# A change to a kernel

A Trainium2 kernel in raw Bass. Each change is traced through the code before it is run; then its result is given, and at the end why.

## The inputs

The reference program's inputs, by name, type and shape:

~~~text
x: float32 [16, 64, 512]
ctx_4096: float32 [16, 64, 512]
mask_1x1xSxS2_ff0: float32 [1, 1, 64, 64]
L0_xattn_Wq: float32 [512, 4096]
L0_xattn_Wk: float32 [512, 512]
L0_xattn_Wv: float32 [512, 512]
L0_xattn_Wo: float32 [4096, 512]
L0_ffn_base_W: float32 [512, 512]
L0_ffn_gate_W: float32 [28, 512]
L0_ffn_lora_A: float32 [28, 8, 512]
L0_ffn_lora_B: float32 [28, 512, 8]
L1_xattn_Wq: float32 [4096, 512]
L1_xattn_Wk: float32 [1024, 512]
L1_xattn_Wv: float32 [1024, 512]
L1_xattn_Wo: float32 [512, 4096]
L1_xattn_q_norm_w: float32 [128]
L1_xattn_k_norm_w: float32 [128]
L1_ffn_W_base: float32 [512, 512]
L1_ffn_gate_W: float32 [8, 512]
L1_ffn_A: float32 [8, 8, 512]
L1_ffn_B: float32 [8, 512, 8]
L2_ffn_router_w: float32 [4, 512]
L2_ffn_A: float32 [4, 16, 512]
L2_ffn_B: float32 [4, 512, 16]
L3_xattn_Wq_w: float32 [512, 512]
L3_xattn_Wq_b: float32 [512]
L3_xattn_Wk_w: float32 [512, 512]
L3_xattn_Wk_b: float32 [512]
L3_xattn_fn_w: float32 [512]
L3_xattn_qn_w: float32 [512]
L3_xattn_kn_w: float32 [512]
L3_ffn_weight: float32 [512, 512]
L3_ffn_bias: float32 [512]
L3_ffn_centroids: float32 [64, 512]
L3_ffn_assignments: int32 [512]
~~~

## The kernel

This version passes the check below. Parts that the changes do not touch are left out, as marked.

~~~python
import concourse.bass as bass
from concourse import mybir
P = 128
B, S, D = 16, 64, 512
TOK = B * S
NT = TOK // P
KT = D // P
HD = 128
HQ = 4
NHG = 32 // HQ
STEPS = NHG * NT
TEMPERATURE, THRESHOLD = 0.1, 0.01
# ... lines 13 to 15 left out
HI, LO = 0, 1
# ... lines 17 to 20 left out
        self.done = done
# ... lines 22 to 36 left out
    def res(self, m):
        return self.base % m
# ... lines 39 to 43 left out
        yield Step(t, n, done=done)
def need(eng, sem, value):
    if isinstance(value, int) and value <= 0:
        return
    eng.wait_ge(sem, value)
# ... lines 49 to 55 left out
def build(nc, io):
    f32, f32r, i32, u32 = mybir.dt.float32, mybir.dt.float32r, mybir.dt.int32, mybir.dt.uint32
    ALU, ACT, AX = mybir.AluOpType, mybir.ActivationFunctionType, mybir.AxisListType
    sb = lambda name, shape, dt=f32: nc.alloc_sbuf_tensor(name, [P, *shape], dt)
    ps = lambda name, shape: nc.alloc_psum_tensor(name, [P, *shape], f32)
    x = sb("x_res", [NT, D])
    hT = sb("hT", [2, KT, NT, 4, S], f32r)
    wq = sb("wq", [2, KT, D], f32r)
# ... lines 64 to 66 left out
    stage_o = sb("stage_o", [KT, D])
# ... lines 68 to 74 left out
    q_sb = sb("q_sb", [D])
# ... lines 76 to 89 left out
    nmr = sb("nmr", [NT])
    rstd = sb("rstd", [NT])
# ... lines 92 to 98 left out
    rms = sb("rms", [2, 5])
# ... lines 100 to 102 left out
    wide = sb("wide", [D])
# ... lines 104 to 118 left out
    psQ, psKV, psY = (ps(n, [D]) for n in ("psQ", "psKV", "psY"))
    psTP = ps("psTP", [2, D])
    psT, psP = psTP[:, 0], psTP[:, 1]
# ... lines 122 to 124 left out
    ld = Sems(nc, "ld")
    A = Sems(nc, "attn")
    ln_even, ln_odd = Sems(nc, "ln_even"), Sems(nc, "ln_odd")
    LNS = [ln_even, ln_odd, ln_even, ln_odd, Sems(nc, "ln_l2"), ln_odd, ln_even, ln_odd]
    out_done = nc.alloc_semaphore("out_done")
    FS = Sems(nc, "ffn")
    M, N3, C3 = Sems(nc, "m2"), Sems(nc, "a3"), Sems(nc, "c3")
# ... lines 132 to 134 left out
        return sum(other is LNS[ln] for other in LNS[:ln]) * NT + n
# ... lines 136 to 147 left out
    FF = [Ffn(0, 1, 28, 8, True, 2.0, 10, 34), Ffn(1, 3, 8, 8, True, 2.0, 28, 67), Ffn(2, 5, 4, 16, False, 4.0, 31, 67)]
    WQ_DENSE = [8, 17]
    class Attn:
# ... lines 151 to 168 left out
        scale = HD ** -0.5
# ... lines 170 to 223 left out
    def ln_bank(ln, n):
        if ln == 0 and n in (0, 3, 5):
            return psY
        if ln == 1:
            return psKV if n < 3 else psT
        if ln in (3, 7):
            return psT if n >= 4 and ln != 7 else psP
        if ln == 2 and (n == NT - 1 or n % 2 == 0):
            return psP if n == NT - 1 else psE
        if ln == 6:
            return psE if n == 0 else psKT if n == 1 else psT if n < 6 else psP
        return {0: psP, 5: psQ}.get(ln, psT)
    def gate_bank(f, n):
        return psS if f.index == 2 else psQ
    def ring3(n):
        return (psKV, psS, psY)[n % 3]
    eT = kT1[:].rearrange("p a h c -> p (a h c)").rearrange("p (h k c) -> p h k c", h=2, k=KT)
    q_e = qT[:].rearrange("p h b g t -> p h (b g t)")
# ... lines 242 to 272 left out
    junk_q = [wide[:, h * HD:(h + 1) * HD] for h in range(HQ)]
# ... lines 274 to 282 left out
    def kept(n):
        return stage_o[:, n] if n < 4 else stage_kv[:, n - 4] if n < 6 else stage_q[:, n - 6]
# ... lines 285 to 287 left out
    def dense_bank(n):
        return psQ if n in (5, 7) else psKV
    def k_bank(n):
        return psE if n < 4 else psKV[:]
    def kT_bank(n):
        return psKT if n < 4 else psT
# ... lines 294 to 300 stand in the diff
        return hT[:, hl, k, :, 0] if wq1_in_context(load) else wq[:, hl, k].rearrange("p (n t) -> p n t", n=NT)
    def q_bank(st):
        return psY if st.t == 1 else psQ
    def wo_ready(st):
        return st.div(8) * 4 + 34
# ... lines 306 to 312 left out
    def _(sp):
# ... lines 314 to 327 left out
        sp.dma_start(stage_o[:], io["ctxT"][0]).then_inc(ld["ctx_in"], 16)
# ... lines 329 to 335 left out
        for half in range(2):
            sp.wait_ge(ld["ctx_lo"], half * 2 + 2)
            sp.wait_ge(ld["ctx_lo_v"], half * 2 + 2)
            if half == 0:
                sp.dma_start(stage_o[:], io["ctxT"][1]).then_inc(ld["ctx_in"], 16)
        sp.dma_start(stage_o[:], io["wo0"][0]).then_inc(ld["wo_in"], 16)
        with sp.Fori(0, 3) as kv:
            load_wq(io["wq0"][kv * 2 + 1], kv * 2 + 1)
            load("wkv", stage_kv[:], io["wkv0"][kv + 1], kv * 2 + 2)
            load("wo", stage_o[:], io["wo0"][kv * 2 + 1], kv * 8 + 4)
            load_wq(io["wq0"][kv * 2 + 2], kv * 2 + 2)
            load("wo", stage_o[:], io["wo0"][kv * 2 + 2], kv * 8 + 8)
        load_wq(io["wq0"][7], 7)
        load("wo", stage_o[:], io["wo0"][7], 28)
        load("wkv", stage_kv[:, :, 0:504], io["ga0"], 8)
        load_wq(io["base0"], 8)
        load("wo", stage_o[0:112, 0:2], io["b0"], 32)
        load("wkv", stage_kv[:], io["wkv1"][0], 10)
        load_wq(io["wq1"][0], 9)
        load("wo", stage_o[:], io["wo1"][0], 34)
        for hg in range(1, NHG + 1):
# ... lines 357 to 361 left out
            if hg < NHG:
                sp.dma_start(stage_kv[:], io["wkv1"][hg]).then_inc(ld["wkv_in"], 16)
                load("wo", stage_o[:], io["wo1"][hg], hg * 4 + 34)
            else:
                sp.dma_start(stage_kv[:, :, 0:144], io["ga1"]).then_inc(ld["wkv_in"], 16)
                load("wo", stage_o[:, 0:1], io["b1"], 66)
        sp.wait_ge(A["squares"], 2 * STEPS)
        for what, r in (("bq3", bias_row["q"]), ("bias3", bias_row["o"])):
            for at in (r, r + 32):
                sp.dma_start(wide[at:at + 1], io[what]).then_inc(ld["vec_in"], 16)
# ... lines 372 to 374 left out
        for n in range(NT):
            if n == 1:
                load("wo", stage_o[:], io["wk3"], 67)
# ... lines 378 to 386 left out
        for j, what in enumerate(("kn3", "qn3")):
            sp.dma_start(stage_o[:, j], row_of(what)).then_inc(ld["fn_in"], 16)
# ... lines 389 to 392 left out
        sp.dma_start(stage_o[:], io["wq3"]).then_inc(ld["wo_in"], 16)
        sp.wait_ge(LNS[5]["tr"], ln_at(5, NT))
        sp.dma_start(xn[:, 1], row_of("fn_w")).then_inc(ld["fn_in"], 16)
        sp.wait_ge(ld["wq_lo"], 40)
        sp.dma_start(stage_o[:], io["w3"]).then_inc(ld["wo_in"], 16)
# ... lines 398 to 401 left out
        sp.dma_start(q_sb[0:64].bitcast(i32), io["asg"].to_broadcast([64, D])).then_inc(ld["asg_in"], 16)
# ... lines 403 to 407 left out
    def _(pool):
# ... lines 409 to 414 left out
        def low(what, dst, stage, hi_count, done=None):
            pool.wait_ge(ld[what + "_hi"], hi_count)
            g.tensor_tensor(dst[LO], stage, dst[HI].bitcast(f32), ALU.subtract).then_inc(ld[done or what + "_lo"], 1)
        def low_ctx(half):
            for k in range(2):
                low("ctx", (ctx_part(HI, k, half), ctx_part(LO, k, half)),
                    stage_o[:, k].rearrange("p (n b t) -> p n b t", n=4, b=2), half * 4 + k + 1)
# ... lines 422 to 424 left out
        def ln_rstd(ln, n):
            pool.wait_ge(LNS[ln]["var"], ln_at(ln, n + 1))
            scale = 1.0 / D ** 3 if ln in (5, 6) else 1.0
            g.tensor_scalar(var_eps[:, n:n + 1], mv[:, n, 1:2], scale, LN_EPS, ALU.mult, ALU.add).then_inc(var_eps_ready, 1)
            eps_added[0] += 1
            pool.wait_ge(var_eps_ready, eps_added[0])
            g.tensor_tensor(rstd[:, n:n + 1], var_eps[:, n:n + 1], minus_half[:, 0:1],
                            ALU.pow).then_inc(LNS[ln]["rstd"], 1)
        def ln_norm(ln, n):
            s = LNS[ln]
            pool.wait_ge(s["rstd"], ln_at(ln, n + 1))
            need(pool, s["tr"], ln_at(ln, n))
            g.tensor_scalar(xn[:, xn_slot(ln, n)], x[:, n], mv[:, n, 0:1], rstd[:, n:n + 1], ALU.subtract,
# ... lines 438 to 451 left out
        def low_wq(load, stage=stage_q):
            for k in range(2):
                low("wq", halves(wq, k), stage[:, k], load * 4 + (k + 1))
        def low_wq0(load):
            low_wq(load)
            low("wq", halves(wq, 2), stage_q[:, 2], load * 4 + 3, "wq_lo_v")
        def low_wo(count, n=KT):
            for k in range(n):
                low("wo", halves(wo, k), stage_o[:, k], count + k + 1)
        def low_wq1(load, k):
            low("wq", (wq_slice(load, HI, k), wq_slice(load, LO, k)), by_eight(stage_q[:, k]), load * 4 + k + 1,
# ... lines 463 to 477 left out
        low_wo(0)
        with pool.Fori(0, 3) as kv:
            low_wq0(kv * 2 + 1)
            low_wo(kv * 8 + 4)
            low_wkv(kv * 2 + 2)
            low_wq0(kv * 2 + 2)
            low_wo(kv * 8 + 8)
        low_wq0(7)
        low_wo(28)
        def low_b(f, count):
            for j in range(f.parts):
                low("wo", (b_rows(f, HI, j), b_rows(f, LO, j)), by_eight(stage_o[0:f.b_rows, j]), count + j + 1)
        for n in range(NT):
# ... lines 491 to 497 stand in the diff
        def power(what, n, col):
            pool.wait_ge(N3["ms_" + what], n + 1)
            g.tensor_tensor(small[:, col + 1:col + 2], small[:, col:col + 1], minus_half[:, 0:1],
                            ALU.pow).then_inc(N3["pw_" + what], 1)
        for n in range(NT):
            ln_rstd(2, n)
            if 2 <= n < 6:
# ... lines 505 to 510 stand in the diff
                ln_rstd(3, t.t - LN_SLOT)
            if t.exists:
                first = HQ if t.t == 2 else 0
                if first:
                    pool.wait_ge(s["ms"], rms_at(t.t) - 1)
                    pool.wait_ge(s["k_read"], t.t + L1.kv_done - 1)
                    g.tensor_tensor(rms[:, t.res(2), 0:first], ms_eps[:, t.res(2), 0:first], minus_half[:, 0:first],
                                    ALU.pow).then_inc(s["rms"], 1)
                pool.wait_ge(s["ms"], rms_at(t.t))
                need(pool, s["k_read"], t.t + L1.kv_done - 1)
                g.tensor_tensor(rms[:, t.res(2), first:5], ms_eps[:, t.res(2), first:5], minus_half[:, first:5],
# ... lines 522 to 528 stand in the diff
            if t.res(8) == 7 and t.exists:
                if t.static and t.t == STEPS - 1:
# ... lines 531 to 538 stand in the diff
        for n in range(5, NT):
            ln_rstd(3, n)
        def scale_wk(k):
            if k == 1:
                pool.wait_ge(ld["wo_in"], 19 * 16)
                pool.wait_ge(ld["small"], 80)
            g.tensor_scalar(stage_o[:, k], stage_o[:, k], fnc[:, k:k + 1], None, ALU.mult).then_inc(N3["wk_scaled"], 1)
        def low_wk(k):
            low("wo", halves(wo, k), stage_o[:, k], 67 + (k or KT))
        def ln_nmr(ln, n, before):
            pool.wait_ge(LNS[ln]["rstd"], ln_at(ln, n + 1))
            pool.wait_ge(before, n + 1 if ln == 5 else ln_at(5, n + 1))
            g.tensor_scalar(nmr[:, n:n + 1], mv[:, n, 0:1], rstd[:, n:n + 1], -1.0 / D, ALU.mult,
                            ALU.mult).then_inc(M[f"nmr{ln}"], 1)
        def middle_step(t):
# ... lines 554 to 560 left out
            if 0 <= t - 3 < NT:
                ln_rstd(5, t - 3)
                ln_nmr(5, t - 3, M["q_exp"])
            if 0 <= e - 2 < NT:
                ln_rstd(6, e - 2)
                ln_nmr(6, e - 2, LNS[5]["xn"])
            if 0 <= t - 1 < NT:
                pool.wait_ge(M["q_hi"], t)
# ... lines 569 to 576 stand in the diff
        for n in range(NT):
            ln_rstd(4, n)
            pool.wait_ge(LNS[4]["rstd"], ln_at(4, n + 1))
            g.tensor_scalar(nmr[:, n:n + 1], mv[:, n, 0:1], rstd[:, n:n + 1], -1.0, ALU.mult,
                            ALU.mult).then_inc(M["nmr"], 1)
# ... lines 582 to 596 left out
        for p in range(NT + 2):
# ... lines 598 to 606 left out
            if 1 <= p < 5:
                power("k", p + 3, 4)
                low("wo", (w3(HI, p - 1), w3(LO, p - 1)), stage_o[:, p - 1], 71 + p)
            if 0 <= a < NT:
                f_lo(a)
            if 0 <= b < NT:
                ln_rstd(7, b)
                pool.wait_ge(LNS[7]["rstd"], ln_at(7, b + 1))
                pool.wait_ge(LNS[6]["xn"], ln_at(6, NT))
                g.tensor_scalar(nmr[:, b:b + 1], mv[:, b, 0:1], rstd[:, b:b + 1], -1.0, ALU.mult,
                                ALU.mult).then_inc(M["nmr7"], 1)
    @block.tensor
    def _(pe):
        mm, tr = nc.tensor.matmul, nc.tensor.transpose
        def wq_split(load, k, both=False):
# ... lines 622 to 629 left out
        def gate_product(f, t):
            s, done = FS, f.done
# ... lines 632 to 643 left out
        def dense_product(f, t):
            s, done = FS, f.done
# ... lines 646 to 656 left out
        def attention(a, next_ln):
            s, keys = A, a.keys
            def scores(u):
                if a.index == 1 and u.t == 0:
                    pe.wait_ge(FS["x_add"], NT)
# ... lines 662 to 708 left out
            def kv_proj(st):
                if st.static and st.t == 0 and a.index == 1:
                    pe.wait_ge(setup["ctxT"], 8)
                    pe.wait_ge(FS["x_add"], NT - 1)
# ... lines 713 to 790 left out
            f = FF[a.index]
            for t in steps(pe, STEPS, a.unroll, a.lead, a.done):
                t1, t2, t3 = t.back(1), t.back(2), t.back(3)
                if a.rms:
# ... lines 795 to 798 left out
                    if t.exists:
                        if t.t == 0:
                            experts(FF[0], NT - 1)
# ... lines 802 to 857 left out
            last, before = Step(STEPS - 1, STEPS, done=a.done), Step(STEPS - 2, STEPS, done=a.done)
# ... lines 859 to 864 left out
            ln_transpose(next_ln, 5, lambda: ln_bank_free(next_ln, 5, last))
            gate_product(f, 1)
            out_proj(last, 0, 4)
            ln_transpose(next_ln, 6, lambda: ln_bank_free(next_ln, 6, last))
        def hidden_transpose(f, n):
# ... lines 870 to 876 stand in the diff
            i.then_inc(s["hid_tr"], 1)
        def experts(f, n):
            s = FS
            pe.wait_ge(s["hidT_lo"], f.done + n + 1)
# ... lines 881 to 884 left out
            for j in range(f.parts):
                passes = ((HI, HI), (HI, LO)) if f.stacked else PASSES
                for i, (hl, wl) in enumerate(passes):
                    if f.dense:
                        out, rows = by_eight(ring3(n)[:]), b_rows(f, wl, j)
                    else:
                        out, rows = halves_of(psKV[:]), b2_rows(wl)
# ... lines 892 to 894 left out
        def ffn_step(f, next_ln, t):
            s, done = FS, f.done
# ... lines 897 to 908 left out
            if t < NT:
                if t > 1:
# ... lines 911 to 913 left out
                    if t == 2:
                        pe.wait_ge(A["x_add"], (f.index + 1) * STEPS)
# ... lines 916 to 948 left out
        def value_product(u):
            pe.wait_ge(M["q_lo"], u + 1)
            pe.wait_ge(M["kvs_lo"], u + 1)
            need(pe, M["y"], u)
            if u == 0:
                pe.wait_ge(FS["hidT_lo"], 2 * NT)
            for c in range(KT):
                q_of = lambda hl: q_e[:, hl, c * P:(c + 1) * P]
# ... lines 957 to 960 left out
        def norm6_transpose(n):
            def free():
# ... lines 963 to 969 left out
                    pe.wait_ge(LNS[6]["lo"], ln_at(6, n))
                if n == 6:
                    pe.wait_ge(FS["hidT_lo"], 3 * NT)
            ln_transpose(6, n, free)
# ... lines 974 to 981 stand in the diff
                    if t == 4:
                        pe.wait_ge(FS["hid"], 2 * NT)
                    need(pe, LNS[5]["lo"], ln_at(5, t - 4))
                ln_transpose(5, t - 4, free)
# ... lines 986 to 991 left out
            if 0 <= e - 1 < NT:
                experts(f, e - 1)
            if 0 <= n - 1 < NT:
                if n == 1:
# ... lines 996 to 1001 stand in the diff
            if t + 1 < NT:
                ctx_transpose(t + 1)
            if 0 <= n < NT:
                if n == 0:
# ... lines 1006 to 1008 left out
            if 0 <= t - 2 < NT:
# ... lines 1010 to 1012 left out
                if u == 0:
                    pe.wait_ge(FS["x_add"], 2 * NT - 2)
# ... lines 1015 to 1019 left out
        def cross_attention(next_ln):
# ... lines 1021 to 1030 left out
            def q_transpose(n):
                pe.wait_ge(s["q_sb"], n + 1)
# ... lines 1033 to 1036 left out
                for k in range(KT):
                    i = tr(psT[:, k * P:(k + 1) * P], q_sb[:, k * P:(k + 1) * P], ident[:])
                i.then_inc(s["q_tr"], 1)
            def q_proj(n, b):
# ... lines 1041 to 1045 left out
                for k in range(KT):
                    if n == 0:
                        pe.wait_ge(ld["wq_lo"], 36 + k + 1)
                    for i, (xl, wl) in enumerate(PASSES):
                        mm(psQ[:], lat(xl, k, n), wq[:, wl, k, :], start=k == 0 and i == 0, stop=False)
# ... lines 1051 to 1066 left out
            def similarity(n):
                pe.wait_ge(LNS[next_ln]["lo"], ln_at(next_ln, n + 1))
                if n == 0:
                    pe.wait_ge(ld["wkv_lo"], 33)
                    pe.wait_ge(FS["hid"], 3 * NT)
# ... lines 1072 to 1099 left out
            for p in range(NT):
# ... lines 1101 to 1124 left out
                if p < 4:
                    if p == 0:
                        pe.wait_ge(FS["x_add"], 3 * NT)
# ... lines 1128 to 1192 left out
    def _(act):
        copy = lambda o, i: nc.scalar.activation(o, i, ACT.Copy)
        def ln_hi(ln, n):
            s = LNS[ln]
            act.wait_ge(s["tr"], ln_at(ln, n + 1))
            copy(lat_all(HI, n), slices(ln_bank(ln, n))).then_inc(s["hi"], 1)
        def high(what, dst, stage, in_count):
            act.wait_ge(ld[what + "_in"], in_count)
            copy(dst, stage).then_inc(ld[what + "_hi"], 1)
        def first_wq(k):
            act.wait_ge(ld[f"slot{k}"], 16)
            copy(wq[:, HI, k], stage_q[:, k]).then_inc(ld["wq_hi"], 1)
# ... lines 1205 to 1222 left out
        def hidden_hi(f, n):
            s = FS
            act.wait_ge(s["hid_tr"], f.done + n + 1)
            need(act, s["experts"], f.done + n)
            copy(hidT(f, n)[0:f.rows, HI, 0:f.parts],
                 hid_bank(f, n)[0:f.rows].rearrange("p (j t) -> p j t", t=P)).then_inc(s["hidT_hi"], 1)
        def gate_exp(f, t):
            act.wait_ge(FS["top"], f.done + t + 1)
            nc.scalar.activation(small[:, 1:2], top[:, 0:1], ACT.Exp, bias=top[:, 1:2], scale=-1.0).then_inc(FS["exp"], 1)
        def attention(a, next_ln):
# ... lines 1233 to 1248 left out
            def scores_lo(u):
                act.wait_ge(s["scores"], u.c + 1)
                need(act, s["exp"], u.c)
                copy(two_by_two(wide), score_parts(LO)).then_inc(s["s_lo"], 1)
            def exps(u):
# ... lines 1254 to 1256 left out
                for j in range(4):
                    at = slice(j * keys, (j + 1) * keys)
                    if a.rms:
                        e = nc.scalar.activation(prob[:, at], s_sb[:, at], ACT.Exp,
                                                 bias=neg_mx[:, j:j + 1], scale=1.0, accum_out=sums[:, j:j + 1])
                    else:
                        e = nc.scalar.activation(prob[:, at], wide[:, at], ACT.Exp,
                                                 bias=neg_mx[:, j:j + 1], scale=a.scale,
                                                 accum_out=sums[:, j:j + 1])
                e.then_inc(s["exp"], 1)
            def unit_hi(k):
                act.wait_ge(s["q_units"], k.t + 1)
                need(act, s["scores"], k.t - 2 + k.res(2))
                copy(unit_in(HI, k), unit_out(k)).then_inc(s["qT_hi"], 1)
            def qT_hi(st):
                act.wait_ge(s["q_tr"], st.t + 1)
                need(act, s["scores"], st.c)
                copy(qT[:, HI], heads(psT[:])).then_inc(s["qT_hi"], 1)
            def kT_hi(st):
                act.wait_ge(s["k_tr"], a.kv_n(st) + 1)
                if a.rms:
                    nc.scalar.activation(a.kT[:, st.res(a.ring), HI], psKV[:, 0:HD], ACT.Identity,
                                         scale=wqk[:, 2:3]).then_inc(s["kT_hi"], 1)
                    return
                copy(a.kT[:, st.res(a.ring), HI], psKV[:, 0:2 * keys]).then_inc(s["kT_hi"], 1)
            def kv_read(st):
                act.wait_ge(s["kv"], a.kv_n(st) + 1)
                need(act, s["k_tr"], a.kv_n(st))
                if a.rms:
# ... lines 1286 to 1289 left out
                    copy(a.v[rows_of(1), st.res(a.ring), 1], psKV[rows_of(1), HD:2 * HD]).then_inc(s["v_hi"], 1)
                    return
                kv = psKV[:].rearrange("p (b c) -> p b c", b=2)
                copy(k_sb[:].rearrange("p (b c) -> p b c", b=2), kv[:, :, 0:HD]).then_inc(s["k_read"], 1)
                copy(a.v[:, st.res(a.ring), HI].rearrange("p (b c) -> p b c", b=2), kv[:, :, HD:256]).then_inc(s["v_hi"], 1)
# ... lines 1295 to 1299 left out
            def pT_hi(u):
                act.wait_ge(s["p_tr"], u.c + 1)
                need(act, s["pv"], u.c)
                if a.rms:
                    copy(p_stack(0, HI)[rows_of(0)], psP[rows_of(0), 0:256])
                    copy(p_stack(1, HI)[rows_of(1)], psP[rows_of(1), 0:256]).then_inc(s["pT_hi"], 1)
# ... lines 1306 to 1310 left out
                copy(pT[:, HI, 0:4 * keys], psP[:, 0:4 * keys]).then_inc(s["pT_hi"], 1)
# ... lines 1312 to 1320 left out
            for t in steps(act, STEPS, a.unroll, a.lead, a.done):
# ... lines 1322 to 1336 left out
                if not a.rms and t.t == STEPS - 1:
                    act.wait_ge(s["q_units"], STEPS)
# ... lines 1339 to 1371 left out
                if a.rms and t.t == STEPS:
                    gate_exp(FF[1], 0)
                if not a.rms and t.t == STEPS:
                    gate_exp(FF[0], 0)
                if t.t == STEPS:
# ... lines 1377 to 1395 left out
                if t.res(8) == 2 and 2 < t.t < STEPS and not a.rms:
# ... lines 1397 to 1415 left out
                if a.rms and t.t == STEPS - 3:
                    high_b(FF[1], 17)
                if not a.rms and t.t == STEPS:
                    high_b(FF[0], 8)
                if a.index == 0 and t.static and t.t == 0:
                    high_ctx(1)
            last = Step(STEPS - 1, STEPS, done=a.done)
            pT_hi(last)
            oT_hi(last)
            hidden_hi(FF[a.index], 0)
            ln_hi(next_ln, 5)
            gate_exp(FF[a.index], 1)
# ... lines 1428 to 1436 left out
        def ffn_step(f, next_ln, t):
            u = t - 1
            norms = norms_of(f, t)
            if 0 < u < NT - (f.index == 1):
                hidden_hi(f, u)
# ... lines 1442 to 1447 left out
        def after0(t):
            if t < 8:
                hl, k = t // 4, t % 4
                copy(ctxT[:, hl, k].rearrange("p (n b t) -> p n b t", n=NT, b=2),
                     hT[:, hl, k, :, 0:4:3, :].bitcast(f32)).then_inc(setup["ctxT"], 1)
            if 4 <= t < 8:
                act.wait_ge(setup["ctxT"], t + 1)
                high_wq1(9, t - 4)
# ... lines 1456 to 1464 stand in the diff
            act.wait_ge(M["k_max"], NT)
            nc.scalar.activation(stage_q[:, n % 4], stage_q[:, n % 4], ACT.Exp, bias=ctx_mx[:, n:n + 1],
                                 scale=1.0, accum_out=sums[:, n % 4:n % 4 + 1]).then_inc(M["e"], 1)
        def wk_hi(k):
            act.wait_ge(N3["wk_scaled"], k or KT)
            copy(wo[:, HI, k], stage_o[:, k]).then_inc(ld["wo_hi"], 1)
        def after1(t):
            if t == 3:
                act.wait_ge(ld["vec_in"], 64)
                act.wait_ge(ld["vec_zero"], 1)
                for r in bias_row.values():
                    copy(pT[r:r + 1, 0], wide[r:r + 1])
                    i = copy(pT[r + 32:r + 33, 1], wide[r + 32:r + 33])
# ... lines 1478 to 1482 left out
            if t == 8:
                act.wait_ge(FS["gate_a"], 2 * NT)
                high_wkv(15, 136)
                high("wkv", b2_rows(HI), stage_kv[:, :, 2 * P:4 * P], 16 * 16)
        def ln_norm_act(ln, n):
            act.wait_ge(M[f"nmr{ln}"], n + 1)
            need(act, LNS[ln]["tr"], ln_at(ln, n))
            nc.scalar.activation(xn[:, xn_slot(ln, n)], x[:, n], ACT.Identity, bias=nmr[:, n:n + 1],
                                 scale=rstd[:, n:n + 1]).then_inc(LNS[ln]["xn"], 1)
        def deviations(ln, n):
            if ln == 5:
                act.wait_ge(M["x_add"], n + 1)
            else:
                act.wait_ge(FS["x_add"], 2 * NT + n + 1)
# ... lines 1497 to 1501 left out
            elif n < NT - 1:
                act.wait_ge(M["q_lo"], NT)
                unused = q_sb[:]
# ... lines 1505 to 1507 left out
            nc.scalar.activation(unused, x[:, n], ACT.Square, bias=mv[:, n, 0:1], scale=-float(D),
                                 accum_out=mv[:, n, 1:2]).then_inc(LNS[ln]["var"], 1)
        def kT_hi(n):
            act.wait_ge(N3["k_tr"], n + 1)
            copy(kT3(HI, n), kT_bank(n).rearrange("p (k b t) -> p k b t", k=KT, b=2)).then_inc(N3["kT_hi"], 1)
        def eT_hi(n):
            act.wait_ge(M["e_tr"], n + 1)
            need(act, M["kv"], n)
            copy(eT[:, HI], slices(psE)).then_inc(M["eT_hi"], 1)
        def kvs_hi(n):
            act.wait_ge(M["kvs"], n + 1)
            need(act, M["out"], n - 1)
            copy(kvs_r[:, n % 2, HI, 0:P], kvs).then_inc(M["kvs_hi"], 1)
        def k_squares(n):
            act.wait_ge(N3["k_in"], n + 1)
            need(act, N3["ms_k"], n)
            need(act, N3["q_sq"], n - 3)
# ... lines 1525 to 1530 stand in the diff
                hidden_hi(f, e - 1)
# ... lines 1532 to 1540 stand in the diff
                deviations(6, e - 2)
            if t == 7:
                gate_exp(f, e)
            if 0 <= t - 3 < NT:
# ... lines 1545 to 1579 stand in the diff
                act.wait_ge(s["f"], n + 1)
                need(act, s["attend"], n - 1)
                copy(f_rs[n % 2][:, HI], stage_q[:, n % 3]).then_inc(s["f_hi"], 1)
            def qT_hi(n):
                act.wait_ge(s["q_tr"], n + 1)
                need(act, s["scores"], n)
                copy(qT3[:, HI], slices(psT)).then_inc(s["qT_hi"], 1)
            def exps(n):
                act.wait_ge(s["neg_max"], n + 1)
                need(act, s["p_tr"], n)
                for b in range(2):
                    rows = slice(b * S, (b + 1) * S)
                    i = nc.scalar.activation(s_sb[rows, b * S:(b + 1) * S], own_scores(n, b), ACT.Exp,
                                             bias=small[rows, 10:11], scale=small[rows, 9:10],
                                             accum_out=small[rows, 11:12])
                i.then_inc(s["exp"], 1)
            def pT_hi(n):
                act.wait_ge(s["p_tr"], n + 1)
                need(act, s["attend"], n)
                copy(pT3[:, HI], psO[:, 1, 0:P]).then_inc(s["pT_hi"], 1)
            def q_read(n):
# ... lines 1601 to 1604 left out
                copy(q_sb[:], psQ[:]).then_inc(s["q_sb"], 1)
# ... lines 1606 to 1608 left out
            def hit_exps(n):
                act.wait_ge(C3["neg_max"], n + 1)
                need(act, C3["hits"], n)
                nc.scalar.activation(hit_exp[:], psS[:, 0:64], ACT.Exp, bias=small[:, 13:14],
                                     scale=1.0 / TEMPERATURE, accum_out=small[:, 14:15]).then_inc(C3["exp"], 1)
            for p in range(NT + 3):
                a, b, c = p - 1, p - 2, p - 3
                if p == 0:
                    hidden_hi(FF[2], NT - 1)
                    deviations(6, NT - 2)
                if 1 < c < NT:
                    ln_norm_act(7, c)
# ... lines 1621 to 1626 left out
                if p in (3, 4):
                    k_squares(p + 3)
                    ln_norm_act(7, c)
# ... lines 1630 to 1637 left out
                if p == 0:
                    act.wait_ge(FS["gate_a"], 3 * NT)
# ... lines 1640 to 1653 left out
                if p < 2:
                    ln_norm_act(6, 6 + p)
                if p < KT:
                    if p == 0:
                        act.wait_ge(s["k"], 4)
                    high("wo", w3(HI, p), stage_o[:, p], 21 * 16)
                if 0 <= c < NT:
                    hit_exps(c)
        act.wait_ge(A["wo_used"], STEPS * 4)
# ... lines 1663 to 1666 left out
        act.wait_ge(A["wo_used"], 2 * STEPS * 4)
# ... lines 1668 to 1676 left out
    def _(dve):
        V = nc.vector
# ... lines 1679 to 1687 left out
        def low_wq(load, *slices):
            for k in slices or (2, 3):
                dve.wait_ge(ld["wq_hi"], load * 4 + (k + 1))
                sub_hi(wq[:, LO, k], stage_q[:, k], wq[:, HI, k]).then_inc(ld["wq_lo_v"], 1)
# ... lines 1692 to 1703 left out
        def ln_norm(ln, n):
            s = LNS[ln]
            dve.wait_ge(s["rstd"], ln_at(ln, n + 1))
# ... lines 1707 to 1709 left out
        def ln_lo(ln, n):
            s = LNS[ln]
            dve.wait_ge(s["hi"], ln_at(ln, n + 1))
            sub_hi(lat_all(LO, n), slices(ln_bank(ln, n)), lat_all(HI, n)).then_inc(s["lo"], 1)
        def hidden_lo(f, n):
            dve.wait_ge(FS["hidT_hi"], f.done + n + 1)
            if f.stacked:
                sub_hi(hidT(f, n)[f.rows:f.b_rows, HI, 0], hid_bank(f, n)[0:f.rows],
                       hidT(f, n)[0:f.rows, HI, 0]).then_inc(FS["hidT_lo"], 1)
                return
            sub_hi(hidT(f, n)[0:f.rows, LO, 0:f.parts], hid_bank(f, n)[0:f.rows].rearrange("p (j t) -> p j t", t=P),
                   hidT(f, n)[0:f.rows, HI, 0:f.parts]).then_inc(FS["hidT_lo"], 1)
        def gates(f, t, u=None, next_ln=None, head=False, found=None):
# ... lines 1723 to 1729 left out
            def gates_of_logits():
                dve.wait_ge(chain, mark(V.tensor_scalar(small[:, 2:3], small[:, 1:2], 1.0, 1.0 / f.scale, ALU.add, ALU.mult)))
# ... lines 1732 to 1765 left out
        def attention(a, next_ln):
# ... lines 1767 to 1769 left out
            def row_max(u):
                dve.wait_ge(s["scores"], u.c + 1)
                need(dve, s["exp"], u.c)
                if not a.rms:
                    dve.wait_ge(s["s_lo"], u.t + 1)
                    V.tensor_tensor(two_by_two(wide), score_parts(HI), two_by_two(wide), ALU.add).then_inc(s["added"], 1)
                    dve.wait_ge(s["added"], u.t + 1)
                    V.tensor_reduce(mx[:], blocks(wide), AX.X, ALU.max).then_inc(s["max"], 1)
# ... lines 1778 to 1787 left out
                V.tensor_scalar(neg_mx[:], mx[:], -1.0 if a.rms else -a.scale, None, ALU.mult).then_inc(s["neg_max"], 1)
# ... lines 1789 to 1806 left out
            def q_normalise(st):
                n = st.res(2)
                dve.wait_ge(s["rms"], rms_at(st.t) - (st.t == 2))
                need(dve, s["q_tr"], st.t)
                four = lambda t: t[:].rearrange("p (h c) -> p h c", h=HQ)
                V.tensor_tensor(four(q_sb), four(q_bank(st)), rms[:, n, 0:HQ].unsqueeze(2).to_broadcast([P, HQ, HD]),
                                ALU.mult).then_inc(s["q_read"], 1)
            def k_normalise(st):
                n = st.res(2)
                dve.wait_ge(s["rms"], rms_at(st.t))
                need(dve, s["k_tr"], a.kv_n(st))
                V.tensor_scalar(k_sb[:, 0:HD], psKV[:, 0:HD], rms[:, n, 4:5], None, ALU.mult).then_inc(s["k_read"], 1)
# ... lines 1819 to 1824 left out
            def kT_lo(st):
                dve.wait_ge(s["kT_hi"], a.kv_n(st) + 1)
                if a.rms:
                    V.scalar_tensor_tensor(a.kT[:, st.res(a.ring), LO], psKV[:, 0:HD], wqk[:, 2:3],
# ... lines 1829 to 1831 left out
                sub_hi(a.kT[:, st.res(a.ring), LO], psKV[:, 0:2 * keys], a.kT[:, st.res(a.ring), HI]).then_inc(s["kT_lo"], 1)
            def v_lo(st):
                dve.wait_ge(s["v_hi"], a.kv_n(st) + 1)
                if a.rms:
                    sub_hi(a.v[rows_of(1), st.res(a.ring), 0], psKV[rows_of(0), HD:2 * HD], a.v[rows_of(0), st.res(a.ring), 0])
                    sub_hi(a.v[rows_of(0), st.res(a.ring), 1], psKV[rows_of(1), HD:2 * HD],
# ... lines 1838 to 1840 left out
                sub_hi(two(a.v[:, st.res(a.ring), LO]), two(psKV[:])[:, :, HD:256],
# ... lines 1842 to 1846 left out
            def last_stats(w):
                if w.static and w.t >= STEPS - NT:
# ... lines 1849 to 1855 left out
            def pT_lo(u):
                dve.wait_ge(s["pT_hi"], pT_own(a, u))
                if a.rms:
                    sub_hi(p_stack(0, LO)[rows_of(0)], psP[rows_of(0), 0:256], p_stack(0, HI)[rows_of(0)])
                    sub_hi(p_stack(1, LO)[rows_of(1)], psP[rows_of(1), 0:256],
                           p_stack(1, HI)[rows_of(1)]).then_inc(s["pT_lo"], 1)
                    return
                sub_hi(pT[:, LO, 0:4 * keys], psP[:, 0:4 * keys], pT[:, HI, 0:4 * keys]).then_inc(s["pT_lo"], 1)
            def wo_head(st, h):
                dve.wait_ge(s["wo_used"], st.div(8) * 32 + a.done * 4 - 3 + h)
                dve.wait_ge(ld["wo_hi"], wo_ready(st) + h)
                V.tensor_copy(wo[:, HI, h], stage_o[:, h]).then_inc(ld["wo_hi"], 1)
# ... lines 1868 to 1870 left out
            for t in steps(dve, STEPS, a.unroll, a.lead, a.done):
# ... lines 1872 to 1879 left out
                if scores_first and not t.exists:
                    ln_lo(next_ln, 3)
# ... lines 1882 to 1885 left out
                if scores_first and not t.exists:
                    found = gates(FF[0], 0, head=True)
# ... lines 1888 to 1897 left out
                if a.rms and t.t == STEPS:
                    gates(FF[1], 0)
# ... lines 1900 to 1902 left out
                for n in between:
                    ln_lo(0, n)
                    x_stats(n + 2)
                if a.rms and t.t == 2:
                    q_normalise(t)
                if t.exists and a.rms:
# ... lines 1909 to 1914 stand in the diff
                    k_normalise(t)
                if t1.exists and not scores_first and not (a.rms and t.t == 1):
                    row_max(t1)
                if a.norm_slot(t) and not a.rms and not scores_first:
                    ln_norm(next_ln, t.t - LN_SLOT)
                for k in units[-1:]:
                    unit_lo(k)
                for n in first if not between else ():
# ... lines 1923 to 1929 stand in the diff
                    low_wq(t.div(8) + 1, 3)
                if a.rms and t.res(8) == 2 and 2 < t.t < STEPS:
                    wo_head(t, 2)
                ahead = not t.exists
# ... lines 1934 to 1938 left out
                if ahead and not a.rms:
                    gates(FF[0], 0, found=found)
# ... lines 1941 to 1947 left out
                if t.exists and a.rms:
                    qT_lo(t)
                    if t.t == 0:
                        ln_lo(2, NT - 1)
                if t2.exists and not a.rms and not ahead:
                    oT_lo(t2)
                if not a.rms and a.norm_slot(t) == "between":
                    ln_lo(next_ln, t.t - LN_SLOT)
                if a.norm_slot(t) == "last" and not t.exists:
                    ln_lo(next_ln, t.t - LN_SLOT)
# ... lines 1958 to 1968 left out
            last, before = Step(STEPS - 1, STEPS, done=a.done), Step(STEPS - 2, STEPS, done=a.done)
# ... lines 1970 to 1974 left out
            hidden_lo(FF[a.index], 0)
            ln_lo(next_ln, 5)
            ln_norm(next_ln, 6)
            gates(FF[a.index], 1)
            x_add(last)
            hidden_lo(FF[a.index], 1)
# ... lines 1981 to 1985 left out
        def features(n):
            if n == 0:
                dve.wait_ge(ld["fn_in"], 48)
# ... lines 1989 to 1993 left out
        def experts_add(f, n):
            dve.wait_ge(FS["experts"], f.done + n + 1)
            if f.dense:
                V.tensor_tensor(x[:, n], x[:, n], ring3(n)[:], ALU.add).then_inc(FS["x_add"], 1)
            else:
                add_and_sum(n, psKV).then_inc(FS["x_add"], 1)
        def stats_after(f, next_ln, n):
            dve.wait_ge(FS["x_add"], f.done + n + 1)
            ln_stats(next_ln, n)
        def ffn_step(f, next_ln, t):
# ... lines 2004 to 2008 left out
            if f.index == 0 and t == 5:
                ln_lo(next_ln, 1)
# ... lines 2011 to 2026 left out
            if norms and t >= NT:
                ln_lo(next_ln, t - 3)
            if t == 3:
                ln_lo(f.ln, NT - 1)
# ... lines 2031 to 2042 left out
            if f.index == 1 and t == 5:
                dve.wait_ge(ld["vec_hi"], 1)
                for r in bias_row.values():
                    lo = slice(r + 32, r + 33)
                    i = sub_hi(pT[lo, 0], wide[lo], pT[lo, 1])
# ... lines 2048 to 2061 left out
        def k_norm(n):
# ... lines 2063 to 2066 left out
            V.scalar_tensor_tensor(k3[:], k_in, col(5), wide[:], ALU.mult, ALU.mult).then_inc(N3["kn"], 1)
# ... lines 2068 to 2082 left out
        def middle_step(t):
            s, f, e, n = M, FF[2], t - 5, t - 9
# ... lines 2085 to 2107 left out
                eT_lo(t)
            if t == NT:
                value_norm(t - 2)
            if 0 <= e < NT:
# ... lines 2112 to 2124 stand in the diff
                ln_lo(6, e - 3)
            if 0 <= n < NT:
                mean_square("k", n, 7, 4)
            if 0 <= n - 1 < NT:
                kT_lo(n - 1)
# ... lines 2130 to 2135 left out
        def cross_attention(next_ln):
# ... lines 2137 to 2174 left out
            for p in range(NT + 3):
                a, b, c, d = p - 1, p - 2, p - 3, p - 4
                if p == 0:
                    hidden_lo(FF[2], NT - 1)
                    k_norm(3)
                    experts_add(FF[2], NT - 1)
                    dve.wait_ge(FS["hid_tr"], 3 * NT)
# ... lines 2182 to 2199 left out
                if p == NT + 1:
                    keep(d - 1)
                    dve.wait_ge(ld["asg_in"], 16)
                    V.tensor_scalar(prob[0:64], q_sb[0:64].bitcast(i32), row_id[0:64], None, ALU.is_equal)
                if 1 < c < NT:
                    ln_lo(next_ln, c)
# ... lines 2206 to 2282 left out
        both = np.concatenate([wk.reshape(KT, P, n, HD), wv.reshape(KT, P, n, HD)], axis=3)
# ... lines 2284 to 2329 left out
~~~

## The check

Each version is built for the chip and then run in the instruction-level simulator with its race detector on. The run must end, and the outputs must be finite and agree with the reference within bounds. A version can fail by a data race, a semaphore race, a deadlock, NaN or inf, wrong values, a read of memory that it has not written, or a refusal by the build. The simulator fills memory that was never written with NaN and refuses most reads of bytes that still belong to an earlier tile.

## Change 1, to the kernel above

~~~diff
--- before.py
+++ after.py
@@ -294,7 +294,7 @@
     def hid_bank(f, n):
         if f.index != 2:
             return psP[:, 0:f.parts * P]
-        return psKV[:, 0:P] if n < 4 else psP[:, 0:P]
+        return psKV[:, 0:P] if n < 3 else psP[:, 0:P]
     def wq1_in_context(load):
         return load >= 9 and load % 2 == 1
     def wq_slice(load, hl, k):
@@ -491,7 +491,7 @@
             ln_rstd(1, n)
             if n == 0:
                 low_wkv(8, 504)
-            if n == 2:
+            if n == 3:
                 low_wq(8)
             if n == 5:
                 low_b(FF[0], 32)
@@ -505,6 +505,8 @@
                 low_wq1(9, n - 2)
             if n == 5:
                 low_wkv(10)
+            if n == 6:
+                low_wo(34, 2)
         s = A
         for t in steps(pool, STEPS, L1.unroll, L1.lead, L1.done):
             if t.static and 0 <= t.t - LN_SLOT < NT:
@@ -522,7 +524,7 @@
                                 ALU.pow).then_inc(s["rms"], 1)
             if t.t == STEPS - 2:
                 low_b(FF[1], 66)
-            if t.exists and t.res(8) in (2, 3, 4, 5, 6, 7):
+            if t.exists and t.res(8) in (2, 3, 4, 5, 6, 7) and t.t < STEPS - 1:
                 pool.wait_ge(s["prob"], t.back(1).c + 1)
             if 3 <= t.res(8) < 7 and t.exists:
                 low_wq1(t.div(8) + 10, t.res(8) - 3)
@@ -531,8 +533,8 @@
                     low_wkv(26, 144)
                 else:
                     low_wkv(t.div(8) * 2 + 12)
-            if t.t < 2:
-                for h in range(2 * t.t, 2 * t.t + 2):
+            if t.t == 0:
+                for h in range(2, KT):
                     low("wo", halves(wo, h), stage_o[:, h], wo_ready(t) + h + 1)
             if t.res(8) == 2 and 2 < t.t < STEPS:
                 low_wo(wo_ready(t))
@@ -569,8 +571,11 @@
                 if e >= 0:
                     pool.wait_ge(FS["hid"], 2 * NT + e + 1)
                 g.tensor_tensor(q_e[:, LO], q_sb[:], q_e[:, HI].bitcast(f32), ALU.subtract).then_inc(M["q_lo"], 1)
-            if t in (11, 12):
-                for k in range(2 * (t - 11), 2 * (t - 11) + 2):
+            if t == 7:
+                pool.wait_ge(ld["fn_in"], 32)
+                g.tensor_tensor(wide[:], stage_o[:, 0], stage_o[:, 1], ALU.mult).then_inc(N3["w"], 1)
+            if t in (9, 10):
+                for k in range(2 * (t - 9), 2 * (t - 9) + 2):
                     low("wq", halves(wq, k), stage_o[:, k], 72 + k + 1)
         pool.wait_ge(N3["ms_f"], 1)
         g.tensor_tensor(rf, ms_rf, minus_half[:], ALU.pow).then_inc(N3["pw_f"], 1)
@@ -870,7 +875,7 @@
             s = FS
             pe.wait_ge(s["hid"], f.done + n + 1)
             need(pe, s["hidT_lo"], f.done + n)
-            if f.index == 2 and n < 4:
+            if f.index == 2 and n < 3:
                 pe.wait_ge(s["x_add"], f.done + n)
             for j in range(f.parts):
                 i = tr(hid_bank(f, n)[0:f.rows, j * P:(j + 1) * P], hid_src(f, n)[:, j * f.rows:(j + 1) * f.rows], ident[:])
@@ -974,8 +979,8 @@
         def middle_step(t):
             s, f, e, n = M, FF[2], t - 5, t - 9
             if 0 <= e - 1 < NT:
-                if e == 5:
-                    pe.wait_ge(s["y"], NT)
+                if e in (4, 5):
+                    pe.wait_ge(s["y"], e + 3)
                 hidden_transpose(f, e - 1)
             if 0 <= t - 4 < NT:
                 def free():
@@ -996,6 +1001,8 @@
                     pe.wait_ge(LNS[6]["lo"], ln_at(6, 2))
                 k_transpose(n - 1)
             if 0 <= t - 2 < NT and t != NT:
+                if t == NT + 1:
+                    pe.wait_ge(FS["hidT_lo"], f.done + 4)
                 value_product(t - 2)
             if t < NT:
                 ctx_product(t)
@@ -1456,9 +1463,9 @@
             if t == 7:
                 act.wait_ge(FS["gate_a"], NT)
                 high_wkv(5)
-            if t in (NT + 1, NT + 2):
+            if t == 8:
                 act.wait_ge(A["wo_used"], STEPS * 4)
-                for h in range(2 * (t - NT - 1), 2 * (t - NT)):
+                for h in range(KT):
                     high("wo", wo[:, HI, h], stage_o[:, h], 10 * 16)
         def ctx_exp(n):
             act.wait_ge(ld[f"slot{n % 4}"], (n // 4 + 2) * 16)
@@ -1525,6 +1532,15 @@
             nc.scalar.activation(junk_3, k_in, ACT.Square, accum_out=small[:, 7:8]).then_inc(N3["k_sq"], 1)
         def middle_step(t):
             s, f, e, n = M, FF[2], t - 5, t - 9
+            def query_exp():
+                act.wait_ge(s["nmr"], t)
+                need(act, s["q_lo"], t - 1)
+                nc.scalar.activation(q_sb[:], x[:, t - 1], ACT.Exp, bias=nmr[:, t - 1:t],
+                                     scale=rstd[:, t - 1:t]).then_inc(s["q_exp"], 1)
+            def query_hi():
+                act.wait_ge(s["q_exp"], t)
+                need(act, s["out"], t - 1)
+                copy(q_e[:, HI], q_sb[:]).then_inc(s["q_hi"], 1)
             if t < NT:
                 eT_hi(t)
             if 0 <= e - 1 < NT:
@@ -1532,9 +1548,12 @@
             if 0 <= t - 1 < NT and t > 4:
                 kvs_hi(t - 1)
             if t == 1:
-                hidden_hi(FF[1], NT - 1)
+                query_exp()
+                query_hi()
             if 1 <= t <= 4:
                 kvs_hi(t - 1)
+            if t == 1:
+                hidden_hi(FF[1], NT - 1)
             if t == 4:
                 ctx_exp(t + 1)
             if 0 <= e - 2 < NT:
@@ -1545,35 +1564,30 @@
                 deviations(5, t - 3)
             if 0 <= e < NT and t not in (7, 8):
                 gate_exp(f, e)
-            if 0 <= t - 1 < NT:
-                act.wait_ge(s["nmr"], t)
-                need(act, s["q_lo"], t - 1)
-                nc.scalar.activation(q_sb[:], x[:, t - 1], ACT.Exp, bias=nmr[:, t - 1:t],
-                                     scale=rstd[:, t - 1:t]).then_inc(s["q_exp"], 1)
+            if 1 < t <= NT:
+                query_exp()
             if 0 <= t - 4 < NT:
                 ln_hi(5, t - 4)
             if t == 8:
                 gate_exp(f, e)
             if 0 <= n - 1 < NT:
                 kT_hi(n - 1)
-            if 0 <= t - 1 < NT:
-                act.wait_ge(s["q_exp"], t)
-                need(act, s["out"], t - 1)
-                copy(q_e[:, HI], q_sb[:]).then_inc(s["q_hi"], 1)
+            if 1 < t <= NT:
+                query_hi()
             if 0 <= t - 3 < NT:
                 ln_norm_act(5, t - 3)
             if t + 2 < NT and t != 3:
                 ctx_exp(t + 2)
-            if t in (10, 11):
-                act.wait_ge(ld["wo_in"], 20 * 16)
-                for k in range(2 * (t - 10), 2 * (t - 10) + 2):
-                    copy(wq[:, HI, k], stage_o[:, k]).then_inc(ld["wq_hi"], 1)
             if 0 <= e - 3 < NT:
                 ln_hi(6, e - 3)
+            if 0 <= e - 2 < NT:
+                ln_norm_act(6, e - 2)
+            if t in (9, 10):
+                act.wait_ge(ld["wo_in"], 20 * 16)
+                for k in range(3) if t == 9 else (3,):
+                    copy(wq[:, HI, k], stage_o[:, k]).then_inc(ld["wq_hi"], 1)
             if 0 <= n < NT:
                 k_squares(n)
-            if 0 <= e - 2 < NT:
-                ln_norm_act(6, e - 2)
         def cross_attention(next_ln):
             s = N3
             def f_hi(n):
@@ -1909,6 +1923,8 @@
                     mean_squares(t)
                 if a.rms and t.t == 1:
                     row_max(t1)
+                    q_normalise(t)
+                    k_normalise(t)
                 if a.kv_new(t):
                     v_lo(t)
                 if a.rms and t.t == 2:
@@ -1923,7 +1939,7 @@
                     ln_lo(0, n)
                 if a.rms and a.norm_slot(t) == "between":
                     ln_lo(next_ln, t.t - LN_SLOT)
-                if t.exists and a.rms and t.t != 2:
+                if t.exists and a.rms and t.t not in (1, 2):
                     q_normalise(t)
                     k_normalise(t)
                 if t.exists and not a.rms and t.res(8) == 6 and t.t < LN_SLOT:
@@ -2112,13 +2128,12 @@
                 gates(f, e)
             if 0 <= t - 2 < NT and t != NT:
                 value_norm(t - 2)
+            if t == NT:
+                ln_lo(5, t - 4)
             if 0 <= e - 1 < NT:
                 experts_add(f, e - 1)
-            if 0 <= t - 4 < NT:
+            if 0 <= t - 4 < NT and t != NT:
                 ln_lo(5, t - 4)
-            if t == 8:
-                dve.wait_ge(ld["fn_in"], 32)
-                V.tensor_tensor(wide[:], stage_o[:, 0], stage_o[:, 1], ALU.mult).then_inc(N3["w"], 1)
             if 0 <= n < NT:
                 k_read(n)
             if 0 <= e - 3 < NT:
~~~

### Trace

1. Hunks in order.
- H1: `hid_bank` for FF[2], tile 3 moves from `psKV[:, 0:P]` to `psP[:, 0:P]`.
- H2: Pool `low_wq(8)` moves from n==2 to n==3.
- H3: Pool `low_wo(34, 2)` added at n==6 of the `ln_rstd(2, n)` loop.
- H4: Pool drops the `prob` wait at the last step.
- H5: Pool low of `wo` load 34 in the layer-1 steps is only h=2,3 at t==0.
- H6: the `wide` product (`N3["w"]`) arrives on Pool at t==7; the `wq` lows move from t 11,12 to t 9,10.
- H7: PE `x_add` wait only for n<3.
- H8: PE waits `y >= e+3` at e=4,5.
- H9: PE waits `hidT_lo >= f.done+4` at t==9.
- H10: ACT `wo` highs, all four at t==8 of `after0`.
- H11-13: ACT `query_exp`/`query_hi` come early at t==1; `hidden_hi(FF[1], 7)` later; `wq` highs at t 9,10, after `ln_norm_act(6, e-2)`.
- H14-15: DVE `q_normalise`/`k_normalise` earlier at t==1.
- H16: DVE `ln_lo(5, 4)` before `experts_add` at t==8; the `wide` product removed.

2. H1, H7, H8, H9: the psP bank. Tile 3 is transposed at e=4, t=9. The moved wait `y >= NT` guarded psP for tile 4, so psP is taken to be the `value_product` output; its lines are left out. PE order: `value_product(t-2)` is skipped at t==8. At t=9, `hidden_transpose(f, 3)` comes first, then `value_product(7)`. Does the transpose overwrite unread y? The wait is `y >= 7`, so tiles 0..6 are evacuated. Tile 6's product is issued in left-out lines around t=8, and DVE has `if t == NT: value_norm(t - 2)`, which precedes in program terms, so 7 is reachable. Does `value_product(7)` overwrite hidden tile 3? H9 waits `hidT_lo >= 16+4`. `hidden_lo` increments it after waiting `hidT_hi`, so both readers of tile 3 are done. At t=10 tile 4 waits `y >= 8` and `need(pe, hidT_lo, f.done+n)`. The bank is handed over by a semaphore each time. The dropped `x_add` wait guarded psKV, which tile 3 no longer writes.

3. Can H9 deadlock? ACT at t=9 issues `hidden_hi(f, 3)` before everything new. It needs `hid_tr` 20 and `experts` 19, both issued by PE earlier. The position of DVE `hidden_lo(f, 3)` is left out. The printed `value_norm(t-2)` at t=9 follows the omitted part of the step. If `hidden_lo(e-1)` lies before it, no cycle forms; this cannot be confirmed from the printed lines.

4. H3, H5, H10: `wo` load 34. `wo_ready(0)` = 34. `low_wo(34, 2)` waits `wo_hi` 35, 36; step 0 waits 37, 38. Four lows, same counts, same order. The old code had t=0: 35, 36 and t=1: 37, 38, so totals agree. ACT highs wait `wo_used >= 256` and `wo_in >= 160`, and the Pool LO writes inherit that through `wo_hi`. Is there a cycle? Pool stalls at n==6 after `ln_rstd(2, 6)`; ACT produces the highs at t==8, which needs only the SP load and finished attention. SP load needs `low_b(FF[0], 32)`, issued at n==5 of the earlier loop. A cycle needs ACT before t==8's `after0` to depend on `rstd(2, 7)`; DVE does `ln_lo(2, NT-1)` only in attention step 0, so tile 7 is late. Do other `wo_hi` increments interleave? `high_b(FF[0], 8)` is earlier on ACT; `wo_head` on DVE waits `wo_hi` at `wo_ready(st)+h` >= 38. Counts stay unambiguous.

5. H2: `low_wq(8)` comes one tile later. Consumers wait on `wq_lo` counts. The gate-0 dense product needs it, and `ln_rstd(1, 3)` needs attention `x_add` statistics only. Order among `wq_lo` increments is unchanged.

6. H4: the dropped wait has no data role for `low_wkv(26, 144)`, which waits `wkv_hi` and writes the weight LO half from `stage_kv`. It paces Pool against DVE. Later Pool work carries its own waits. One ordering is lost only for accesses that leaned on `prob` at step 63; `low_b(FF[1], 66)` precedes it already.

7. H6, the `wide` product on Pool. Operands are SBUF fp32, legal for GpSimd. `stage_o[:, 0:2]` is written by the `kn3`/`qn3` loads, covered by `fn_in >= 32`. The last earlier users of `wide`: the bias rows, read by ACT in `after1` t==3 and by DVE in `ffn_step` t==5 of FF[1]. Is Pool ordered after these? Pool at t==7 has passed `ln_rstd(5, 4)`, `M["q_hi"] >= 7` (ACT, middle step 7) and `FS["hid"] >= 19` (after DVE gating in the middle steps). These increments are on later instructions of the same engines, which the Trainium skill, page "PSUM — Partial Sum Buffer", calls strict FIFO queues. The discard target `unused` of `deviations` is partly left out; the printed branch uses `q_sb`. Does `fn_in` arrive in time? SP issues those loads after `wk3` is consumed; the waits are left out. Pool waiting at t==7 blocks only if `low_wk` is later than t==7 in Pool order, which is not printed. The reader `k_norm` and the `wq3` overwrite of `stage_o` have their waits left out; `N3["w"]` is still incremented once.

8. H6/H13, `wq` from `stage_o`. ACT copies k=0,1,2 at t=9 and k=3 at t=10, after `wo_in >= 320`; `wq_hi` goes 73..76. Pool t=9 waits 73, 74; t=10 waits 75, 76. Counts agree. Is `wq` still read by PE one step earlier? FF[2] has `dense` False, so no dense product reads it. SP's `wq3` load precedes `sp.wait_ge(LNS[5]["tr"], ...)` and needs `w`, now produced one step earlier. Cycle test: Pool t=9 does `ln_nmr(6, 2)` before the lows; ACT t=9 does `ln_norm_act(6, 2)` before the highs. Pool t=10 `ln_nmr(6, 3)` precedes its wait on 76. The order is acyclic.

9. H11-12, t==1. `query_exp` waits `nmr >= 1`, writes `q_sb`; `query_hi` waits `q_exp >= 1`, writes `q_e[:, HI]` in `qT`. `q_sb` was free after attention, and `qT` once PE's `experts(FF[1], 0)` had read it. The move puts them ahead of `kvs_hi(0)` and `hidden_hi(FF[1], 7)`. `nmr` for tile 0 needs `var(4, 0)`, independent of tile 7's hidden path. `hidden_hi(FF[1], 7)` behind `kvs_hi(0)` deadlocks only if `kvs` 1 needs `hidT_hi` 16; `value_product(0)` waits `hidT_lo`, but it follows `kvs`. The DVE order at t=1 is left out.

10. H14-15. At t==1 `q_normalise` waits `rms_at(1)` and `q_tr` 1; `mean_squares(t)` is issued before it. `k_normalise` now precedes `v_lo(1)`; both read psKV on DVE. ACT `kv_read` also reads psKV: is it overlapped? `rms` depends on `ms`, which follows ACT's squares, while the `v_hi` copy follows in `kv_read`. Formerly `v_lo` waited `v_hi` first. At t==2 the printed context shows `v_lo` ahead of the normalise calls. At t==1 the `v_hi` wait no longer precedes `k_normalise`. The Trainium skill, page "PSUM — Partial Sum Buffer", states that ScalarE and VectorE reads of one bank and quadrant collide. Whether `a.kv_new(1)` holds, and whether the squares increment follows the v copy, is left out. Step 1 is not a multiple of 8 but kv is per tile, so this stays open.

11. H16. `ln_lo(5, 4)` waits `hi`, from ACT `ln_hi(5, 4)` at t=8, after PE's transpose, which precedes `experts(f, 2)` in PE order. No cycle.

12. Weighing. No certain fault appears in printed lines. Counts match in steps 4 and 8. The riskiest new access is the psP write of hidden tile 3, closed by `pe.wait_ge(s["y"], e + 3)` and the `hidT_lo` wait. The open psKV read pair of step 10 is the main possible race. The forecast is a pass, with moderate confidence.

Verdict before the run: it passes the check (chance of passing: 60 in 100).

### Result

The version failed with a data race.

~~~text
PsumBankConflict: PSUM bank conflict (core 0): DVE READ(psKV) and the earlier Activation READ(psKV) both use PSUM bank 1, partitions 0-31, and nothing orders them: the earlier instruction is Activation instruction #769 and engine DVE is only synchronized with Activation instructions through #768.
Prior Instruction I-15149 : ACT Activation out=[dt.float32r@v1_set+256:[[1024, 64], [1, 128]]] in=[dt.float32@psKV_set+128:[[512, 64], [1, 128]], 0, 1, 0] func=ActivationFunctionType.Copy 
Current Instruction I-19930 : DVE TensorScalarPtr wait:S[attn_k_tr]>=33 out=[dt.float32@k_sb_set:[[256, 128], [1, 128]]] in=[dt.float32@psKV_set:[[512, 128], [1, 128]], dt.float32@rms_set+9:[[10, 128], [1, 1]]] op0=AluOpType.mult reverse0=False op1=AluOpType.bypass reverse1=False apply_transpose=False is_tensor_scalar_addr=False is_scalar_tensor_tensor=False is_tensor_tensor_scan=False negate_second_output=False  update:S[attn_k_read]++1
~~~

## Trying a fix

Step 10 found it: Activation #769, the first v copy of `kv_read`, against `k_normalise(t)` at t==1, with DVE synchronized only through #768. The repair has `k_normalise` follow `v_lo`, whose `v_hi` wait covers both copies, as at t==2; `q_normalise` stays early.

~~~diff
--- before.py
+++ after.py
@@ -1925,8 +1925,7 @@
                     row_max(t1)
                     q_normalise(t)
-                    k_normalise(t)
                 if a.kv_new(t):
                     v_lo(t)
-                if a.rms and t.t == 2:
+                if a.rms and t.t in (1, 2):
                     k_normalise(t)
                 if t1.exists and not scores_first and not (a.rms and t.t == 1):
~~~

`v_lo` waits for `v_hi`, so both value copies from `psKV` by ACT precede `k_normalise` at step 1. `k_read` is still raised once per step and in the same order, and `v_lo` never needed `k_normalise` first. The early `q_normalise` reads `psY` and adds no `psKV` read. The remaining risk is a second fault in the moved `wide` product or the `hidT_lo` wait, whose neighbours are partly left out. Chance of passing: 75 in 100.

The patched version passed the check.

The run confirms that the race is gone and shows no second fault; the patched version was not run on a chip. The patch cures the fault: `k_normalise` again follows the `v_hi` wait. It gives up only that call's place ahead of `v_lo(1)`, and no other printed place needs mending. The line of #769 is left out, but the message shows it: a copy from `psKV_set+128`, on a bank range that includes partitions 0-31, into `v1_set+256`, with no semaphore update. It is thus not the printed copy of `rows_of(1)` that raises `v_hi`, but the value copy of the other rows. No run tested the other hunks alone.

## Why change 1 failed

The rule that decides the case comes from the Trainium skill, page "PSUM — Partial Sum Buffer": two engines on one bank and quadrant at once collide, even when both read and the columns are disjoint. In the passing kernel the call stood after `v_lo(t)`, whose `dve.wait_ge(s["v_hi"], a.kv_n(st) + 1)` ordered it behind the value copies. By that page, an overlap on a chip raises `PSUM_COLLISION` and can return wrong data; whether the reads overlap in time there is not run.

The trace in hindsight. Step 10 found the pair, then ended "so this stays open", and step 12 forecast a pass. That assumed, unchecked, that `kv_new(1)` was false or that `rms` covered the value copies.

The printed code pointed against both. The old code ran `k_normalise` on psKV at every rms step, and Pool's `need(pool, s["k_read"], t.t + L1.kv_done - 1)` counts one key read per step, so a fresh key and value product at step 1 was the likely reading. The t==2 case issues `q_normalise` early yet holds `k_normalise` until after `v_lo`. Step 10 misread this case: it put `v_lo` ahead of both normalise calls, but only `k_normalise` stands after it. No printed wait replaced `v_hi`, so a race was the better forecast.

Step 10 spoke of one value copy; the message names the one that raises no semaphore, which the later increment of `v_hi` covers. The counts in steps 2, 4, 7 and 8 recount correctly. The trace named no second fault, and the other moves stand unchanged in the patched version, which passed.

To carry over. When an engine's access to a PSUM bank moves above a neighbouring call, list the waits that call held, and find what still orders the access against each other engine's accesses to the same bank and quadrant. If nothing does, the pair is unordered and a race, even for two reads of disjoint columns. If the lines that could order it are left out, do not assume that they do.
